# A change to a kernel

A Trainium2 kernel in Tile. Each change is traced through the code before it is run; then its result is given, and at the end why.

## The inputs

The reference program's inputs, by name, type and shape:

~~~text
L0_attn_x: float32 [8, 1024, 256]
L0_attn_w_qkv: float32 [768, 256]
L0_attn_w_proj: float32 [256, 256]
L0_attn_b_proj: float32 [256]
L0_ffn_gate_w: float32 [16, 256]
L0_ffn_gate_b: float32 [16]
L0_ffn_We1: float32 [16, 256, 128]
L0_ffn_be1: float32 [16, 128]
L0_ffn_We2: float32 [16, 128, 256]
L0_ffn_be2: float32 [16, 256]
L0_ffn_We3: float32 [16, 256, 128]
L0_ffn_be3: float32 [16, 128]
L0_ffn_ws1: float32 [256, 256]
L0_ffn_bs1: float32 [256]
L0_ffn_ws2: float32 [256, 256]
L0_ffn_bs2: float32 [256]
L0_ffn_ws3: float32 [256, 256]
L0_ffn_bs3: float32 [256]
~~~

## The kernel

This version passes the check below. Parts that the changes do not touch are left out, as marked.

~~~python
from contextlib import ExitStack
import concourse.bass as bass
import concourse.tile as tile
from concourse import mybir
from concourse.ap import dram_disjoint_views
from concourse.masks import make_identity
from concourse._compat import with_exitstack
F32 = mybir.dt.float32
I32 = mybir.dt.int32
BF16 = mybir.dt.bfloat16
U32 = mybir.dt.uint32
AF = mybir.ActivationFunctionType
ALU = mybir.AluOpType
AX = mybir.AxisListType
PSUM = bass.MemoryType.PSUM
P = 128
BIG = 3.0e38
LN_EPS = 1e-5
ATTN_EPS = 1.1920928955078125e-07
@with_exitstack
def macaron_kernel(
    ctx: ExitStack,
    tc: tile.TileContext,
    x: bass.AP,
    w_qkT: bass.AP,
    w_v: bass.AP,
    w_projT: bass.AP,
    b_proj: bass.AP,
    gate_wT: bass.AP,
    gate_b: bass.AP,
    wexp: bass.AP,
    be2: bass.AP,
    ws1: bass.AP,
    ws2: bass.AP,
    ws3: bass.AP,
    bs2: bass.AP,
    bcol: bass.AP,
    out: bass.AP,
):
    nc = tc.nc
    B, N, D = x.shape
    E = wexp.shape[1]
    WROW = wexp.shape[2]
    HD = 16
    H = D // HD
    NT = N // P
    NC = D // P
    NS = ws1.shape[1] // P
    TB = 512
    TPB = TB // P
    NB = N // TB
    NG = 4
    EPG = E // NG
    T = B * N
    K = 2
    RB = 256
# ... lines 57 to 68 stand in the diff
    ps_h = ctx.enter_context(tc.tile_pool(name="ps_h", bufs=2, space=PSUM))
    ps_y = ctx.enter_context(tc.tile_pool(name="ps_y", bufs=2, space=PSUM))
# ... lines 71 to 81 stand in the diff
        for i in range(pieces):
            nc.sync.dma_start(
                out=xt[:, i * n : (i + 1) * n, :], in_=src[:, i * n : (i + 1) * n, :]
            )
        return xt
    xs = {0: load_x(0, x_v[0], 4)}
    gwT = wp.tile([P, NC, E], F32, name="gwT")
# ... lines 89 to 94 stand in the diff
    ws3_sb = wp.tile([P, NC, NS * P], F32, name="ws3_sb")
    ws2_sb = wp.tile([P, NS, D], F32, name="ws2_sb")
    nc.scalar.dma_start(out=ws1_sb[:], in_=ws1.rearrange("(c p) i -> p c i", p=P))
    nc.scalar.dma_start(out=ws3_sb[:], in_=ws3.rearrange("(c p) i -> p c i", p=P))
    nc.scalar.dma_start(out=ws2_sb[:], in_=ws2.rearrange("(s p) d -> p s d", p=P))
    hb2 = const.tile([P, D], F32, name="hb2")
    nc.sync.dma_start(out=hb2[:], in_=bs2.partition_broadcast(P))
# ... lines 102 to 110 stand in the diff
    def load_late_weights():
# ... lines 112 to 118 stand in the diff
    ident = const.tile([P, P], F32, name="ident")
# ... lines 120 to 130 stand in the diff
        out=headmask[:], in_=headmask[:], pattern=[[-HD, P // HD], [0, HD]],
        compare_op=ALU.is_ge, fill=0.0, base=0, channel_multiplier=1,
    )
    nc.gpsimd.affine_select(
        out=headmask[:], in_=headmask[:], pattern=[[HD, P // HD], [0, HD]],
        compare_op=ALU.is_ge, fill=0.0, base=HD - 1, channel_multiplier=-1,
    )
    mask2d = headmask.rearrange("p h d -> p (h d)")
    ones = const.tile([P, P], F32, name="ones")
    nc.gpsimd.memset(ones[:], 1.0)
    nlow = const.tile([P, P], F32, name="nlow")
    nc.gpsimd.memset(nlow[:], -1.0)
    nc.gpsimd.affine_select(
        out=nlow[:], in_=nlow[:], pattern=[[-1, P]], compare_op=ALU.is_ge, fill=0.0,
        base=0, channel_multiplier=1,
    )
# ... lines 147 to 195 stand in the diff
        )
        nc.vector.tensor_tensor(
            oh, oh, rev[:, E - n : E].unsqueeze(1).to_broadcast([P, NT, n]), ALU.mult
        )
        nc.vector.tensor_reduce(mx[:], oh, axis=AX.X, op=ALU.max)
# ... lines 201 to 230 stand in the diff
        nc.vector.tensor_tensor(
            pr[:], pg[:], sm[:].unsqueeze(2).to_broadcast([P, NT, E]), ALU.subtract
        )
        nc.scalar.activation(pr[:], pr[:], AF.Exp)
        nc.vector.tensor_reduce(sm[:], pr[:], axis=AX.X, op=ALU.add)
        nc.vector.reciprocal(sm[:], sm[:])
# ... lines 237 to 242 stand in the diff
        )
        pairs = sc.rearrange("p j (q two) -> p (j q) two", two=2)
        npair = NT * E // 2
        hi = rp.tile([P, npair], F32, tag="hi", name=f"hi_{name}")
# ... lines 247 to 251 left out
        gs = rp.tile([P, NT, NG], F32, tag="gs", name=f"gs_{name}")
        g2 = rp.tile([P, NT * NG], F32, tag="g2", name=f"g2_{name}")
        l2 = rp.tile([P, NT * NG], F32, tag="l2", name=f"l2_{name}")
        gsv = gs.rearrange("p j g -> p (j g)")
        nc.vector.tensor_tensor(l2[:], lv[:, :, 0], lv[:, :, 1], ALU.max)
        nc.vector.tensor_tensor(g2[:], hv[:, :, 0], hv[:, :, 1], ALU.min)
# ... lines 258 to 277 stand in the diff
            sel.rearrange("p e j -> p j e"), oh[:, :, 0, :], oh[:, :, 1, :], ALU.add
        )
        nc.vector.tensor_tensor_scan(
            cum.rearrange("p e j -> p (e j)"), scanm.rearrange("p e j -> p (e j)"),
            sel.rearrange("p e j -> p (e j)"), 0.0, ALU.mult, ALU.add,
        )
        pr_ = ps_m.tile([P, E * NT + E], F32, tag="m", name=f"prk_{name}")
        nc.tensor.matmul(
            pr_[:, 0 : E * NT], nlow[:], sel.rearrange("p e j -> p (e j)"),
            start=True, stop=False,
        )
        nc.tensor.matmul(
            pr_[:, 0 : E * NT], ones[:], cum.rearrange("p e j -> p (e j)"),
            start=False, stop=True,
        )
# ... lines 293 to 338 stand in the diff
                min_val=0, max_val=E * CAP - RB,
                skip_runtime_bounds_check_because="counts of rows are at most all tokens",
            )
            for e in range(e0, e0 + VL):
# ... lines 343 to 425 stand in the diff
            pt = ps_m.tile([P, NC, RB], F32, tag="m", name=f"pxg_{which}_{i}")
            for s in range(NR):
                for c in range(NC):
                    nc.tensor.transpose(
                        pt[:, c, s * P : (s + 1) * P], xg[:, s, c * P : (c + 1) * P], ident[:]
                    )
            xgT = mid.tile([P, NC, RB], F32, tag="u2", name=f"xgT_{which}_{i}", bufs=3)
            nc.scalar.copy(xgT[:], pt[:])
            p1 = ps_h.tile([P, RB], F32, tag="p1", name=f"q1_{which}_{i}")
            p3 = ps_h.tile([P, RB], F32, tag="p3", name=f"q3_{which}_{i}")
            for pt_, o in ((p1, 0), (p3, NC * P)):
                for c in range(NC):
                    nc.tensor.matmul(
                        pt_[:], wc[:, o + c * P : o + (c + 1) * P], xgT[:, c, :],
                        start=(c == 0), stop=(c == NC - 1),
                    )
            h = mid.tile([P, RB], F32, tag="hb", name=f"hb_{which}_{i}", bufs=2)
            o = 2 * NC * P + D
            nc.scalar.activation(h[:], p1[:], AF.Silu, bias=wc[:, o : o + 1])
# ... lines 445 to 479 stand in the diff
                p3 = ps_h.tile([P, TB], F32, tag="p3", name=f"p3_{name}_{nb}_{s}")
# ... lines 481 to 487 stand in the diff
                nc.scalar.activation(h[:], p1[:], AF.Silu, bias=bc[:, s : s + 1])
                nc.vector.scalar_tensor_tensor(
                    h[:], p3[:], bc[:, NS + s : NS + s + 1], h[:], ALU.add, ALU.mult
                )
                hs.append(h)
                yield
            for t0 in range(0, TPB, 2):
                py = ps_y.tile([P, 2, D], F32, tag="y", name=f"py_{name}_{nb}_{t0}")
                for t in (t0, t0 + 1):
                    for s in range(NS):
                        nc.tensor.matmul(
                            py[:, t - t0, :], hs[s][:, t * P : (t + 1) * P], ws2_sb[:, s, :],
                            start=(s == 0), stop=(s == NS - 1),
                        )
                j = nb * TPB + t0
                nc.vector.scalar_tensor_tensor(
# ... lines 504 to 577 stand in the diff
            for c in range(NC):
                nc.tensor.matmul(
                    pcx[:], wv_sb[:, c, c2 * P : (c2 + 1) * P],
                    gs[:, c, c2 * P : (c2 + 1) * P], start=(c == 0), stop=(c == NC - 1),
                )
            nc.vector.tensor_tensor(cm[:, c2, :], pcx[:], mask2d, ALU.mult)
        mm = big.tile([P, NC, D], F32, tag="wc", name=f"mm_{b}", bufs=2)
        for c2 in range(NC):
            pm = ps_y.tile([P, D], F32, tag="y", name=f"pm_{b}_{c2}")
# ... lines 587 to 670 stand in the diff
    import concourse.bacc as _bacc
    from concourse.bass_utils import run_bass_kernel_spmd as _run
    a = {k: _np.asarray(v) for k, v in inputs.items()}
    f = lambda n: a["L0_ffn_" + n]
    E, NS = f("be1").shape[0], f("bs1").shape[0] // P
    D = f("We1").shape[1]
    by_chunk = lambda w: w.reshape(E, D // P, P, P).transpose(2, 0, 1, 3).reshape(P, E, -1)
    wexp = _np.concatenate(
        [
            by_chunk(f("We1")), by_chunk(f("We3")), f("We2").transpose(1, 0, 2),
            f("be1").T[:, :, None], f("be3").T[:, :, None],
        ],
        axis=2,
    )
    bcol = _np.concatenate([f("bs1").reshape(NS, P).T, f("bs3").reshape(NS, P).T], axis=1)
    w_qkv = a["L0_attn_w_qkv"]
    given = {
        "x": a["L0_attn_x"],
        "w_qkT": w_qkv[: 2 * D].T,
        "w_v": w_qkv[2 * D :].T,
        "w_projT": a["L0_attn_w_proj"].T,
        "b_proj": a["L0_attn_b_proj"],
        "gate_wT": f("gate_w").T,
        "gate_b": f("gate_b"),
        "wexp": wexp,
        "be2": f("be2"),
# ... lines 697 to 704 left out
    for name, v in given.items():
        v = _np.ascontiguousarray(v)
        arrays[f"in_{name}_dram"] = v
        args.append(
            nc.dram_tensor(
                f"in_{name}_dram", v.shape, mybir.dt.from_np(v.dtype), kind="ExternalInput"
            ).ap()
        )
    args.append(nc.dram_tensor("out_0_dram", _SHAPE, F32, kind="ExternalOutput").ap())
# ... lines 714 to 717 left out
~~~

## The check

Each version is built for the chip and then run in the instruction-level simulator with its race detector on. The run must end, and the outputs must be finite and agree with the reference within bounds. A version can fail by a data race, a semaphore race, a deadlock, NaN or inf, wrong values, a read of memory that it has not written, or a refusal by the build. The simulator fills memory that was never written with NaN and refuses most reads of bytes that still belong to an earlier tile. Tile gives a tile its slot at its first write; tiles of one tag take their slots in the order in which the code first writes them, while other ready work may be reordered; a deadlock over slots is found when the kernel is built.

## Change 1, to the kernel above

~~~diff
--- before.py
+++ after.py
@@ -57,12 +57,15 @@
     NR = RB // P
     NBLK = (K * T) // RB + E - 1
     CAP = T + RB
+    DR = D + 8
+    SKIP = 1 << 24
+    HT = TPB
     VL = 8
     NBP = -(-NBLK // VL) * VL
     MB = T // RB
     const = ctx.enter_context(tc.tile_pool(name="const", bufs=1))
     wp = ctx.enter_context(tc.tile_pool(name="weights", bufs=1))
-    xpool = ctx.enter_context(tc.tile_pool(name="xres", bufs=3))
+    xpool = ctx.enter_context(tc.tile_pool(name="xres", bufs=4))
     big = ctx.enter_context(tc.tile_pool(name="big", bufs=3))
     mid = ctx.enter_context(tc.tile_pool(name="mid", bufs=3))
     rp = ctx.enter_context(tc.tile_pool(name="route", bufs=1))
@@ -71,11 +74,13 @@
     ps_m = ctx.enter_context(tc.tile_pool(name="ps_m", bufs=2, space=PSUM))
     x_v = x.rearrange("b (p j) d -> b p j d", p=P)
     out_v = out.rearrange("b (p j) d -> b p j d", p=P)
-    xs_d = tc.dram_tile([E * CAP, D], F32, name="xs_d")
-    ys_d = tc.dram_tile([NBLK * RB, D], F32, name="ys_d")
+    xs_d = tc.dram_tile([E * CAP + RB, DR], F32, name="xs_d")
+    xs_views = dram_disjoint_views(xs_d, B * NT * K + E + 1)
+    ys_d = tc.dram_tile([K * T, D], F32, name="ys_d")
+    ys_views = dram_disjoint_views(ys_d, NBLK * NR)
+    ys_v = ys_d.rearrange("(k b p j) d -> k b p j d", k=K, b=B, p=P)
     xk_d = [tc.dram_tile([P, NT, D], F32, name=f"xk_{b}") for b in range(B)]
-    xt_d = [tc.dram_tile([P, NC, N], F32, name=f"xt_{b}") for b in range(B)]
-    xs_views = dram_disjoint_views(xs_d, B * NT * K + E)
+    xt_d = [tc.dram_tile([NB, P, NC, TB], F32, name=f"xt_{b}") for b in range(B)]
     def load_x(b, src, pieces=1):
         xt = xpool.tile([P, NT, D], F32, tag="x", name=f"x_{b}")
         n = NT // pieces
@@ -89,6 +94,7 @@
     nc.sync.dma_start(out=gwT[:], in_=gate_wT.rearrange("(c p) e -> p c e", p=P))
     gb = const.tile([P, E], F32, name="gb")
     nc.sync.dma_start(out=gb[:], in_=gate_b.partition_broadcast(P))
+    xs[1] = load_x(1, x_v[1], 2)
     bc = const.tile([P, 2 * NS], F32, name="bc")
     nc.sync.dma_start(out=bc[:], in_=bcol)
     ws1_sb = wp.tile([P, NC, NS * P], F32, name="ws1_sb")
@@ -102,9 +108,7 @@
     nc.vector.tensor_scalar(hb2[:], hb2[:], 0.5, None, ALU.mult)
     bpj = const.tile([P, D], F32, name="bpj")
     nc.sync.dma_start(out=bpj[:], in_=b_proj.partition_broadcast(P))
-    xs[1] = load_x(1, x_v[1])
     wall = wp.tile([P, E, WROW], F32, name="wall")
-    b2all = wp.tile([P, E, D], F32, name="b2all")
     wqk_sb = wp.tile([P, NC, 2 * D], F32, name="wqk_sb")
     wv_sb = wp.tile([P, NC, D], F32, name="wv_sb")
     wproj_sb = wp.tile([P, NC, D], F32, name="wproj_sb")
@@ -112,7 +116,6 @@
         for g in range(4):
             es = slice(g * E // 4, (g + 1) * E // 4)
             nc.sync.dma_start(out=wall[:, es, :], in_=wexp[:, es, :])
-            nc.sync.dma_start(out=b2all[:, es, :], in_=be2[es].partition_broadcast(P))
         nc.sync.dma_start(out=wqk_sb[:], in_=w_qkT.rearrange("(c p) f -> p c f", p=P))
         nc.sync.dma_start(out=wv_sb[:], in_=w_v.rearrange("(c p) f -> p c f", p=P))
         nc.sync.dma_start(out=wproj_sb[:], in_=w_projT.rearrange("(c p) f -> p c f", p=P))
@@ -120,11 +123,24 @@
     make_identity(nc, ident[:])
     eps_ln = const.tile([P, 1], F32, name="eps_ln")
     nc.gpsimd.memset(eps_ln[:], LN_EPS)
-    rev = const.tile([P, E], F32, name="rev")
-    eoff = const.tile([P, E], F32, name="eoff")
-    for e in range(E):
-        nc.gpsimd.memset(rev[:, e : e + 1], float(E - e))
-        nc.gpsimd.memset(eoff[:, e : e + 1], float(e * CAP))
+    def ramp(n, first, step, name):
+        t = const.tile([P, n], F32, name=name)
+        nc.gpsimd.iota(
+            t[:], pattern=[[step, n]], base=first, channel_multiplier=0,
+            allow_small_or_imprecise_dtypes=True,
+        )
+        return t
+    rev = ramp(E, E, -1, "rev")
+    eoff = ramp(E, 0, CAP, "eoff")
+    iblk = ramp(NBP, 0, 1, "iblk")
+    imb = ramp(MB, 0, RB, "imb")
+    gm1 = ramp(NG, -1, 1, "gm1")
+    before = const.tile([P, NG, NG], F32, name="before")
+    nc.gpsimd.memset(before[:], 1.0)
+    nc.gpsimd.affine_select(
+        out=before[:], in_=before[:], pattern=[[-1, NG], [1, NG]],
+        compare_op=ALU.is_gt, fill=0.0, base=0, channel_multiplier=0,
+    )
     headmask = const.tile([P, P // HD, HD], F32, name="headmask")
     nc.gpsimd.memset(headmask[:], 1.0)
     nc.gpsimd.affine_select(
@@ -147,49 +163,48 @@
     scanm = const.tile([P, E, NT], F32, name="scanm")
     nc.gpsimd.memset(scanm[:], 1.0)
     nc.gpsimd.memset(scanm[:, :, 0:1], 0.0)
-    iblk = const.tile([P, NBP], F32, name="iblk")
-    nc.gpsimd.iota(
-        iblk[:], pattern=[[1, NBP]], base=0, channel_multiplier=0,
-        allow_small_or_imprecise_dtypes=True,
-    )
-    imb = const.tile([P, MB], F32, name="imb")
-    nc.gpsimd.iota(
-        imb[:], pattern=[[RB, MB]], base=0, channel_multiplier=0,
-        allow_small_or_imprecise_dtypes=True,
-    )
-    def layernorm(xt, name):
+    def half(tag, shape, name, dtype=F32):
+        bufs = {"xn": 8, "xnT": 6, "k": 2}[tag]
+        return big.tile(shape, dtype, tag=tag, name=name, bufs=bufs)
+    def layernorm(xt, name, res, width):
         mv = rp.tile([P, NT, 2], F32, tag="mv", name=f"mv_{name}", bufs=2)
         for j in range(NT):
             st = rp.tile([P, 6], F32, tag="st", name=f"st_{name}_{j}", bufs=4)
             nc.vector.bn_stats(out=st[:], in_=xt[:, j, :])
             nc.vector.bn_aggr(out=mv[:, j, :], in_=st[:])
+            if j % 2:
+                yield
         rstd = rp.tile([P, NT], F32, tag="rstd", name=f"rstd_{name}", bufs=2)
         nc.scalar.activation(rstd[:], mv[:, :, 1], AF.Sqrt, bias=eps_ln[:])
         nc.vector.reciprocal(rstd[:], rstd[:])
         nmr = rp.tile([P, NT], F32, tag="nmr", name=f"nmr_{name}", bufs=2)
         nc.vector.scalar_tensor_tensor(nmr[:], mv[:, :, 0], -1.0, rstd[:], ALU.mult, ALU.mult)
-        xn = big.tile([P, NT, D], F32, tag="xn", name=f"xn_{name}", bufs=2)
-        for j in range(NT):
-            nc.scalar.activation(
-                xn[:, j, :], xt[:, j, :], AF.Identity, bias=nmr[:, j : j + 1],
-                scale=rstd[:, j : j + 1],
-            )
-        return xn
-    def transposed(xn, name):
-        xnT = big.tile([P, NC, N], F32, tag="xnT", name=f"xnT_{name}", bufs=3)
         for nb in range(NB):
+            xn = half("xn", [P, HT, width], f"xn_{name}_{nb}")
+            for t in range(HT):
+                j = nb * HT + t
+                nc.scalar.activation(
+                    xn[:, t, 0:D], xt[:, j, :], AF.Identity, bias=nmr[:, j : j + 1],
+                    scale=rstd[:, j : j + 1],
+                )
+            res.append(xn)
+            yield
+    def transposed(xns, name, res):
+        for nb, xn in enumerate(xns):
+            xnT = half("xnT", [P, NC, TB], f"xnT_{name}_{nb}")
             for c in range(NC):
                 pt = ps_m.tile([P, TPB, P], F32, tag="m", name=f"pt_{name}_{nb}_{c}")
                 for t in range(TPB):
                     nc.tensor.transpose(
-                        pt[:, t, :], xn[:, nb * TPB + t, c * P : (c + 1) * P], ident[:]
+                        pt[:, t, :], xn[:, t, c * P : (c + 1) * P], ident[:]
                     )
-                nc.scalar.copy(
-                    xnT[:, c, nb * TB : (nb + 1) * TB], pt.rearrange("p t n -> p (t n)")
-                )
-        return xnT
+                nc.scalar.copy(xnT[:, c, :], pt.rearrange("p t n -> p (t n)"))
+            res.append(xnT)
+            yield
+    def tile_of(halves, c, j):
+        return halves[j // HT][:, c, (j % HT) * P : (j % HT + 1) * P]
     def pick_first_max(vals, n, name, oh):
-        mx = rp.tile([P, NT], F32, tag=f"mx{n}", name=f"mx_{name}")
+        mx = rp.tile([P, NT], F32, tag="mx", name=f"mx_{name}")
         nc.vector.tensor_reduce(mx[:], vals, axis=AX.X, op=ALU.max)
         nc.vector.tensor_tensor(
             oh, vals, mx[:].unsqueeze(2).to_broadcast([P, NT, n]), ALU.is_equal
@@ -201,30 +216,20 @@
         nc.vector.tensor_tensor(
             oh, oh, mx[:].unsqueeze(2).to_broadcast([P, NT, n]), ALU.is_equal
         )
-    def pick_top2(vals, n, name, oh1, oh2):
-        pick_first_max(vals, n, f"{name}a", oh1)
-        rest = rp.tile([P, NT, n], F32, tag=f"rest{n}", name=f"rest_{name}")
-        nc.vector.scalar_tensor_tensor(rest[:], oh1, -BIG, vals, ALU.mult, ALU.add)
-        pick_first_max(rest[:], n, f"{name}b", oh2)
-    class Route:
-        pass
-    def new_route(which):
-        r = Route()
-        r.oh = rp.tile([P, B * NT, K, E], BF16, tag="oh", name=f"oh_{which}")
-        r.row = rp.tile([P, B * NT, K], F32, tag="row", name=f"row_{which}")
-        r.cw = rp.tile([P, B * NT, K], F32, tag="cw", name=f"cw_{which}", bufs=2)
-        r.base = rp.tile([P, E], F32, tag="base", name=f"base_{which}", bufs=2)
-        nc.gpsimd.tensor_copy(r.base[:], eoff[:])
-        return r
-    def route(r, which, b, xnT):
+    def new_base(which):
+        base = rp.tile([P, E], F32, tag="base", name=f"base_{which}", bufs=2)
+        nc.gpsimd.tensor_copy(base[:], eoff[:])
+        return base
+    def route(base, which, b, xns, xnT):
         name = f"{which}_{b}"
         pg = ps_m.tile([P, NT, E], F32, tag="m", name=f"pg_{name}")
         for j in range(NT):
             for c in range(NC):
                 nc.tensor.matmul(
-                    pg[:, j, :], xnT[:, c, j * P : (j + 1) * P], gwT[:, c, :],
+                    pg[:, j, :], tile_of(xnT, c, j), gwT[:, c, :],
                     start=(c == 0), stop=(c == NC - 1),
                 )
+        yield
         sm = rp.tile([P, NT], F32, tag="sm", name=f"sm_{name}")
         pr = rp.tile([P, NT, E], F32, tag="pr", name=f"pr_{name}")
         nc.vector.tensor_reduce(sm[:], pg[:], axis=AX.X, op=ALU.max)
@@ -237,6 +242,7 @@
         nc.vector.tensor_tensor(
             pr[:], pr[:], sm[:].unsqueeze(2).to_broadcast([P, NT, E]), ALU.mult
         )
+        yield
         sc = rp.tile([P, NT, E], F32, tag="sc", name=f"sc_{name}")
         nc.vector.tensor_tensor(
             sc[:], pr[:], gb[:].unsqueeze(1).to_broadcast([P, NT, E]), ALU.add
@@ -258,20 +264,36 @@
         nc.vector.tensor_tensor(g2[:], g2[:], l2[:], ALU.max)
         nc.vector.tensor_tensor(gsv, hv[:, :, 0], hv[:, :, 1], ALU.max)
         nc.vector.tensor_tensor(gsv, gsv, g2[:], ALU.add)
-        ka = rp.tile([P, NT, NG], F32, tag="ka", name=f"ka_{name}")
-        kb = rp.tile([P, NT, NG], F32, tag="kb", name=f"kb_{name}")
-        pick_top2(gs[:], NG, f"g_{name}", ka[:], kb[:])
-        nc.vector.tensor_tensor(ka[:], ka[:], kb[:], ALU.add)
-        nc.vector.tensor_scalar(ka[:], ka[:], BIG, -BIG, ALU.mult, ALU.add)
+        yield
+        cg = rp.tile([P, NT, NG, NG], F32, tag="cg", name=f"cg_{name}")
+        nc.vector.tensor_tensor(
+            cg[:], gs[:].unsqueeze(3).to_broadcast([P, NT, NG, NG]),
+            gs[:].unsqueeze(2).to_broadcast([P, NT, NG, NG]), ALU.is_ge,
+        )
+        nc.vector.tensor_tensor(
+            cg[:], cg[:], before[:].unsqueeze(1).to_broadcast([P, NT, NG, NG]), ALU.mult
+        )
+        won = rp.tile([P, NT, NG], F32, tag="won", name=f"won_{name}")
+        lost = rp.tile([P, NT, NG], F32, tag="lost", name=f"lost_{name}")
+        nc.vector.tensor_reduce(lost[:], cg.rearrange("p j a g -> p j g a"), axis=AX.X, op=ALU.add)
+        nc.vector.tensor_reduce(won[:], cg[:], axis=AX.X, op=ALU.add)
+        nc.vector.tensor_tensor(lost[:], lost[:], won[:], ALU.subtract)
+        nc.vector.tensor_tensor(
+            lost[:], lost[:], gm1[:].unsqueeze(1).to_broadcast([P, NT, NG]), ALU.is_ge
+        )
         scv = sc.rearrange("p j (g e) -> p (j g) e", e=EPG)
-        nc.vector.tensor_tensor(
-            scv, scv,
-            ka.rearrange("p j g -> p (j g)").unsqueeze(2).to_broadcast([P, NT * NG, EPG]),
-            ALU.add,
-        )
-        js = slice(b * NT, (b + 1) * NT)
-        oh = r.oh[:, js]
-        pick_top2(sc[:], E, f"e_{name}", oh[:, :, 0, :], oh[:, :, 1, :])
+        nc.vector.scalar_tensor_tensor(
+            scv,
+            lost.rearrange("p j g -> p (j g)").unsqueeze(2).to_broadcast([P, NT * NG, EPG]),
+            -BIG, scv, ALU.mult, ALU.add,
+        )
+        yield
+        oh = rp.tile([P, NT, K, E], F32, tag="oh", name=f"oh_{name}")
+        rest = rp.tile([P, NT, E], F32, tag="rest", name=f"rest_{name}")
+        pick_first_max(sc[:], E, f"{name}a", oh[:, :, 0, :])
+        nc.vector.scalar_tensor_tensor(rest[:], oh[:, :, 0, :], -BIG, sc[:], ALU.mult, ALU.add)
+        yield
+        pick_first_max(rest[:], E, f"{name}b", oh[:, :, 1, :])
         sel = rp.tile([P, E, NT], F32, tag="sel", name=f"sel_{name}")
         cum = rp.tile([P, E, NT], F32, tag="cum", name=f"cum_{name}")
         nc.vector.tensor_tensor(
@@ -293,46 +315,61 @@
         nc.tensor.matmul(
             pr_[:, E * NT : E * NT + E], ones[:], cum[:, :, NT - 1], start=True, stop=True
         )
+        yield
+        tmp2 = rp.tile([P, NT, K, E], F32, tag="tmp", name=f"tmpw_{name}")
+        nc.vector.tensor_tensor(
+            tmp2[:], oh[:], pr[:].unsqueeze(2).to_broadcast([P, NT, K, E]), ALU.mult
+        )
+        cw = rp.tile([P, NT, K], F32, tag="cw", name=f"cw_{name}", bufs=2)
+        nc.vector.tensor_reduce(cw[:], tmp2[:], axis=AX.X, op=ALU.add)
         rk = rp.tile([P, E, NT], F32, tag="rk", name=f"rk_{name}")
         nc.vector.tensor_tensor(
             rk[:], pr_[:, 0 : E * NT].rearrange("p (e j) -> p e j", j=NT),
-            r.base[:].unsqueeze(2).to_broadcast([P, E, NT]), ALU.add,
-        )
-        nc.vector.tensor_tensor(
-            r.base[:], r.base[:], pr_[:, E * NT : E * NT + E], ALU.add
-        )
+            base[:].unsqueeze(2).to_broadcast([P, E, NT]), ALU.add,
+        )
+        nc.vector.tensor_tensor(base[:], base[:], pr_[:, E * NT : E * NT + E], ALU.add)
         tmp = rp.tile([P, NT, K, E], F32, tag="tmp", name=f"tmp_{name}")
         nc.vector.tensor_tensor(
-            tmp[:], oh,
+            tmp[:], oh[:],
             rk.rearrange("p e j -> p j e").unsqueeze(2).to_broadcast([P, NT, K, E]),
             ALU.mult,
         )
-        nc.vector.tensor_reduce(r.row[:, js, :], tmp[:], axis=AX.X, op=ALU.add)
+        row = rp.tile([P, NT, K], F32, tag="row", name=f"row_{name}")
+        nc.vector.tensor_reduce(row[:], tmp[:], axis=AX.X, op=ALU.add)
         rowi = rp.tile([P, NT, K], I32, tag="rowi", name=f"rowi_{name}", bufs=2)
-        nc.vector.tensor_copy(rowi[:], r.row[:, js, :])
-        tmp2 = rp.tile([P, NT, K, E], F32, tag="tmp", name=f"tmp2_{name}")
-        nc.vector.tensor_tensor(
-            tmp2[:], oh, pr[:].unsqueeze(2).to_broadcast([P, NT, K, E]), ALU.mult
-        )
-        nc.vector.tensor_reduce(r.cw[:, js, :], tmp2[:], axis=AX.X, op=ALU.add)
-        nc.vector.tensor_scalar(r.cw[:, js, :], r.cw[:, js, :], 0.5, None, ALU.mult)
-        return rowi
-    def dispatch(b, xn, rowi):
-        for j in range(NT):
-            for k in range(K):
-                v = xs_views[(b * NT + j) * K + k]
-                nc.gpsimd.indirect_dma_start(
-                    out=v[:, :],
-                    out_offset=bass.IndirectOffsetOnAxis(ap=rowi[:, j, k : k + 1], axis=0),
-                    in_=xn[:, j, :], in_offset=None,
-                )
-    def block_map(r, which):
-        cnt = rp.tile([P, E], F32, tag="cnt", name=f"cnt_{which}")
-        nc.vector.tensor_tensor(cnt[:], r.base[:], eoff[:], ALU.subtract)
+        nc.vector.tensor_copy(rowi[:], row[:])
+        yield
+        for k in range(K):
+            for nb in range(NB):
+                xn = xns[nb]
+                js = slice(nb * HT, (nb + 1) * HT)
+                nc.gpsimd.iota(
+                    xn[:, :, D : D + 1].bitcast(I32), pattern=[[1, HT], [0, 1]],
+                    base=k * T + b * N + nb * HT, channel_multiplier=NT,
+                )
+                nc.gpsimd.tensor_scalar(
+                    xn[:, :, D + 1 : D + 2], cw[:, js, k : k + 1], 0.5, None, ALU.mult
+                )
+                for t in range(HT):
+                    j = nb * HT + t
+                    v = xs_views[(b * NT + j) * K + k]
+                    nc.gpsimd.indirect_dma_start(
+                        out=v[:, :],
+                        out_offset=bass.IndirectOffsetOnAxis(
+                            ap=rowi[:, j, k : k + 1], axis=0
+                        ),
+                        in_=xn[:, t, :], in_offset=None,
+                    )
+                yield
+    def block_map(base, which):
         last = rp.tile([1, E], I32, tag="last", name=f"last_{which}")
-        nc.vector.tensor_copy(last[:], r.base[0:1, :])
-        zeros = big.tile([P, NR, D], F32, tag="wc", name=f"zeros_{which}", bufs=2)
-        nc.gpsimd.memset(zeros[:], 0.0)
+        nc.vector.tensor_copy(last[:], base[0:1, :])
+        fill = big.tile([P, NR, DR], F32, tag="wc", name=f"fill_{which}", bufs=2)
+        nc.gpsimd.memset(fill[:], 0.0)
+        nc.gpsimd.iota(
+            fill[:, :, D : D + 1].bitcast(I32), pattern=[[0, NR], [0, 1]], base=SKIP,
+            channel_multiplier=0,
+        )
         for e0 in range(0, E, VL):
             _, lv = nc.values_load_multi_w_load_instructions(
                 last[0:1, e0 : e0 + VL], engines=[mybir.EngineType.SP],
@@ -343,83 +380,74 @@
                 v = xs_views[B * NT * K + e]
                 nc.sync.dma_start(
                     out=v[bass.ds(lv[e - e0], RB), :].rearrange("(p s) d -> p s d", s=NR),
-                    in_=zeros[:],
-                )
-        big_ = mid.tile([P, E, MB], F32, tag="u1", bufs=4, name=f"nbt_{which}")
-        nc.vector.tensor_tensor(
-            big_[:], cnt[:].unsqueeze(2).to_broadcast([P, E, MB]),
-            imb[:].unsqueeze(1).to_broadcast([P, E, MB]), ALU.is_gt,
-        )
-        nb_ = rp.tile([P, E], F32, tag="nb", name=f"nb_{which}")
+                    in_=fill[:],
+                )
+        v = xs_views[B * NT * K + E]
+        nc.sync.dma_start(
+            out=v[E * CAP : E * CAP + RB, :].rearrange("(p s) d -> p s d", s=NR), in_=fill[:]
+        )
+        cnt = rp.tile([1, E], F32, tag="cnt", name=f"cnt_{which}")
+        nc.vector.tensor_tensor(cnt[:], base[0:1, :], eoff[0:1, :], ALU.subtract)
+        big_ = half("xn", [1, E, MB], f"more_{which}")
+        nc.vector.tensor_tensor(
+            big_[:], cnt[:].unsqueeze(2).to_broadcast([1, E, MB]),
+            imb[0:1, :].unsqueeze(1).to_broadcast([1, E, MB]), ALU.is_gt,
+        )
+        nb_ = rp.tile([1, E], F32, tag="nb", name=f"nb_{which}")
         nc.vector.tensor_reduce(nb_[:], big_[:], axis=AX.X, op=ALU.add)
-        end = rp.tile([P, E], F32, tag="end", name=f"end_{which}")
-        nc.vector.tensor_tensor_scan(end[:], ones[:, 0:E], nb_[:], 0.0, ALU.mult, ALU.add)
-        cmp_ = big.tile([1, NBP, E], F32, tag="kq", bufs=1, name=f"cmp_{which}")
+        end = rp.tile([1, E], F32, tag="end", name=f"end_{which}")
+        nc.vector.tensor_tensor_scan(end[:], ones[0:1, 0:E], nb_[:], 0.0, ALU.mult, ALU.add)
+        cmp_ = half("xn", [1, NBP, E], f"after_{which}", BF16)
         nc.vector.tensor_tensor(
             cmp_[:], iblk[0:1, :].unsqueeze(2).to_broadcast([1, NBP, E]),
-            end[0:1, :].unsqueeze(1).to_broadcast([1, NBP, E]), ALU.is_ge,
+            end[:].unsqueeze(1).to_broadcast([1, NBP, E]), ALU.is_ge,
         )
         ev = rp.tile([1, NBP], F32, tag="ev", name=f"ev_{which}")
         rv = rp.tile([1, NBP], F32, tag="rv", name=f"rv_{which}")
         ok = rp.tile([1, NBP], F32, tag="ok", name=f"ok_{which}")
         nc.vector.tensor_reduce(ev[:], cmp_[:], axis=AX.X, op=ALU.add)
         nc.vector.tensor_tensor(
-            cmp_[:], cmp_[:], nb_[0:1, :].unsqueeze(1).to_broadcast([1, NBP, E]), ALU.mult
+            cmp_[:], cmp_[:], nb_[:].unsqueeze(1).to_broadcast([1, NBP, E]), ALU.mult
         )
         nc.vector.tensor_reduce(rv[:], cmp_[:], axis=AX.X, op=ALU.add)
         nc.vector.tensor_scalar(ok[:], ev[:], float(E), float(RB), ALU.is_lt, ALU.mult)
-        nc.vector.tensor_scalar(ev[:], ev[:], float(E - 1), None, ALU.min)
         nc.vector.tensor_tensor(rv[:], iblk[0:1, :], rv[:], ALU.subtract)
         nc.vector.tensor_tensor(rv[:], rv[:], ok[:], ALU.mult)
-        r.emap = rp.tile([1, NBP], I32, tag="emap", name=f"emap_{which}", bufs=2)
-        nc.vector.tensor_copy(r.emap[:], ev[:])
         nc.vector.scalar_tensor_tensor(rv[:], ev[:], float(CAP), rv[:], ALU.mult, ALU.add)
-        r.rmap = rp.tile([1, NBP], I32, tag="rmap", name=f"rmap_{which}", bufs=2)
-        nc.vector.tensor_copy(r.rmap[:], rv[:])
-        shift = rp.tile([P, E], F32, tag="shift", name=f"shift_{which}", bufs=2)
-        nc.vector.tensor_tensor(shift[:], end[:], nb_[:], ALU.subtract)
-        nc.vector.scalar_tensor_tensor(
-            shift[:], shift[:], float(RB), eoff[:], ALU.mult, ALU.subtract
-        )
-        r.shift = shift
-        r.ypos = rp.tile([P, B * NT, K], I32, tag="ypos", name=f"ypos_{which}", bufs=2)
-    def out_rows(r, which, b):
-        js = slice(b * NT, (b + 1) * NT)
-        tmp = rp.tile([P, NT * K, E], F32, tag="tmp", name=f"tmpy_{which}_{b}")
-        nc.vector.tensor_tensor(
-            tmp[:], r.oh[:, js].rearrange("p j k e -> p (j k) e"),
-            r.shift[:].unsqueeze(1).to_broadcast([P, NT * K, E]), ALU.mult,
-        )
-        yp = rp.tile([P, NT * K], F32, tag="yp", name=f"yp_{which}_{b}")
-        nc.vector.tensor_reduce(yp[:], tmp[:], axis=AX.X, op=ALU.add)
-        nc.vector.tensor_tensor(
-            r.ypos[:, js, :].rearrange("p j k -> p (j k)"), yp[:],
-            r.row[:, js, :].rearrange("p j k -> p (j k)"), ALU.add,
-        )
-    def blocks(r, which):
+        rmap = rp.tile([1, NBP], I32, tag="rmap", name=f"rmap_{which}", bufs=2)
+        nc.vector.tensor_copy(rmap[:], rv[:])
+        nc.vector.tensor_scalar(ev[:], ev[:], float(E - 1), None, ALU.min)
+        emap = rp.tile([1, NBP], I32, tag="emap", name=f"emap_{which}", bufs=2)
+        nc.vector.tensor_copy(emap[:], ev[:])
+        return emap, rmap
+    def blocks(maps, which):
+        emap, rmap = maps
         evals, rvals = {}, {}
         st = {}
+        ENG = mybir.EngineType
         def load(i):
             if i % VL == 0:
                 _, evals[i // VL] = nc.values_load_multi_w_load_instructions(
-                    r.emap[0:1, i : i + VL], engines=[mybir.EngineType.Pool],
+                    emap[0:1, i : i + VL], engines=[ENG.SP, ENG.DVE],
                     min_val=0, max_val=E - 1,
                     skip_runtime_bounds_check_because="block_map clamps it",
                 )
                 _, rvals[i // VL] = nc.values_load_multi_w_load_instructions(
-                    r.rmap[0:1, i : i + VL], engines=[mybir.EngineType.SP],
-                    min_val=0, max_val=E * CAP - RB,
+                    rmap[0:1, i : i + VL], engines=[ENG.SP],
+                    min_val=0, max_val=E * CAP,
                     skip_runtime_bounds_check_because="block_map clamps it",
                 )
             ev, rv = evals[i // VL][i % VL], rvals[i // VL][i % VL]
-            xg = mid.tile([P, NR, D], F32, tag="u1", name=f"xg_{which}_{i}", bufs=4)
+            xg = mid.tile([P, NR, DR], F32, tag="u1", name=f"xg_{which}_{i}", bufs=5)
             nc.sync.dma_start(
                 out=xg[:], in_=xs_d[bass.ds(rv, RB), :].rearrange("(p s) d -> p s d", s=NR)
             )
+            b2c = mid.tile([P, D], F32, tag="b2c", name=f"b2c_{which}_{i}", bufs=2)
+            nc.sync.dma_start(
+                out=b2c[:], in_=be2[bass.ds(ev, 1), :].to_broadcast([P, D])
+            )
             wc = big.tile([P, WROW], F32, tag="wc", name=f"wc_{which}_{i}", bufs=2)
-            nc.gpsimd.tensor_copy(wc[:].unsqueeze(1), wall[:, bass.ds(ev, 1), :])
-            b2c = mid.tile([P, D], F32, tag="b2c", name=f"b2c_{which}_{i}", bufs=2)
-            nc.gpsimd.tensor_copy(b2c[:].unsqueeze(1), b2all[:, bass.ds(ev, 1), :])
+            nc.vector.tensor_copy(wc[:].unsqueeze(1), wall[:, bass.ds(ev, 1), :])
             st[i] = (xg, wc, b2c)
         def first(i):
             xg, wc, b2c = st[i]
@@ -445,35 +473,45 @@
             nc.vector.scalar_tensor_tensor(
                 h[:], p3[:], wc[:, o + 1 : o + 2], h[:], ALU.add, ALU.mult
             )
-            st[i] = (h, wc, b2c)
+            st[i] = (xg, h, wc, b2c)
         def second(i):
-            h, wc, b2c = st.pop(i)
+            xg, h, wc, b2c = st.pop(i)
             py = ps_y.tile([P, NR, D], F32, tag="y", name=f"qy_{which}_{i}")
+            yo = mid.tile([P, NR, D], F32, tag="u3", name=f"yo_{which}_{i}", bufs=3)
             for s in range(NR):
                 nc.tensor.matmul(
                     py[:, s, :], h[:, s * P : (s + 1) * P],
                     wc[:, 2 * NC * P : 2 * NC * P + D], start=True, stop=True,
                 )
-            yo = mid.tile([P, NR, D], F32, tag="u3", name=f"yo_{which}_{i}", bufs=2)
-            nc.vector.tensor_tensor(
-                yo[:], py[:], b2c[:].unsqueeze(1).to_broadcast([P, NR, D]), ALU.add
-            )
-            nc.sync.dma_start(
-                out=ys_d[i * RB : (i + 1) * RB, :].rearrange("(p s) d -> p s d", s=NR),
-                in_=yo[:],
-            )
+            for s in range(NR):
+                nc.scalar.activation(
+                    yo[:, s, :], py[:, s, :], AF.Copy, scale=xg[:, s, D + 1 : D + 2]
+                )
+                nc.vector.scalar_tensor_tensor(
+                    yo[:, s, :], b2c[:], xg[:, s, D + 1 : D + 2], yo[:, s, :],
+                    ALU.mult, ALU.add,
+                )
+                nc.gpsimd.indirect_dma_start(
+                    out=ys_views[i * NR + s][:, :],
+                    out_offset=bass.IndirectOffsetOnAxis(
+                        ap=xg[:, s, D : D + 1].bitcast(I32), axis=0
+                    ),
+                    in_=yo[:, s, :], in_offset=None,
+                    bounds_check=K * T - 1, oob_is_err=False,
+                )
         for i in range(NBLK):
             load(i)
             first(i)
             if i >= 1:
                 second(i - 1)
-            if i < B:
-                out_rows(r, which, i)
             yield
         second(NBLK - 1)
     def shared_units(xt, xnT, name):
         for nb in range(NB):
-            cols = slice(nb * TB, (nb + 1) * TB)
+            nc.vector.tensor_tensor(
+                xt[:, nb * HT : (nb + 1) * HT, :], xt[:, nb * HT : (nb + 1) * HT, :],
+                hb2[:].unsqueeze(1).to_broadcast([P, HT, D]), ALU.add,
+            )
             hs = []
             for s in range(NS):
                 p1 = ps_h.tile([P, TB], F32, tag="p1", name=f"p1_{name}_{nb}_{s}")
@@ -481,7 +519,7 @@
                 for pt, w in ((p1, ws1_sb), (p3, ws3_sb)):
                     for c in range(NC):
                         nc.tensor.matmul(
-                            pt[:], w[:, c, s * P : (s + 1) * P], xnT[:, c, cols],
+                            pt[:], w[:, c, s * P : (s + 1) * P], xnT[nb][:, c, :],
                             start=(c == 0), stop=(c == NC - 1),
                         )
                 h = mid.tile([P, TB], F32, tag="u2", name=f"hs_{name}_{nb}_{s}", bufs=3)
@@ -504,74 +542,75 @@
                     xt[:, j : j + 2, :], py[:], 0.5, xt[:, j : j + 2, :], ALU.mult, ALU.add
                 )
                 yield
-    def combine(r, which, b, xt):
+    def combine(which, b, xt):
+        for j in range(0, NT, 2):
+            for k in range(K):
+                y = mid.tile([P, 2, D], F32, tag="u1", name=f"y_{which}_{b}_{j}_{k}", bufs=5)
+                nc.sync.dma_start(out=y[:], in_=ys_v[k, b, :, j : j + 2, :])
+                nc.vector.tensor_tensor(
+                    xt[:, j : j + 2, :], xt[:, j : j + 2, :], y[:], ALU.add
+                )
+            yield
+    def attention(b, xt, axn, axnT):
+        kh, qh = [], []
+        ks = mid.tile([P, NB, D], F32, tag="u3", name=f"ks_{b}", bufs=3)
+        pgs = [
+            ps_h.tile([P, D], F32, tag="p3", name=f"pgs_{b}_{c}") for c in range(NC)
+        ]
+        nc.vector.tensor_tensor(
+            xt[:], xt[:], bpj[:].unsqueeze(1).to_broadcast([P, NT, D]), ALU.add
+        )
         for j in range(NT):
-            g = mid.tile([P, K, D], F32, tag="u1", name=f"g_{which}_{b}_{j}", bufs=4)
-            for k in range(K):
-                nc.gpsimd.indirect_dma_start(
-                    out=g[:, k, :], out_offset=None, in_=ys_d[:, :],
-                    in_offset=bass.IndirectOffsetOnAxis(
-                        ap=r.ypos[:, b * NT + j, k : k + 1], axis=0
-                    ),
-                )
-            for k in range(K):
-                nc.vector.scalar_tensor_tensor(
-                    xt[:, j, :], g[:, k, :], r.cw[:, b * NT + j, k : k + 1], xt[:, j, :],
-                    ALU.mult, ALU.add,
-                )
-            yield
-    def add_bias(xt, bias):
-        nc.gpsimd.tensor_tensor(
-            xt[:], xt[:], bias[:].unsqueeze(1).to_broadcast([P, NT, D]), ALU.add
-        )
-    def attention(b, xt):
-        axn = layernorm(xt, f"a{b}")
-        add_bias(xt, bpj)
-        axnT = transposed(axn, f"a{b}")
-        yield
-        kq = big.tile([P, NT, 2 * D], F32, tag="kq", name=f"kq_{b}", bufs=1)
-        for j in range(NT):
-            pk = ps_h.tile([P, 2 * D], F32, tag="p1", name=f"pk_{b}_{j}")
+            nb, t = divmod(j, HT)
+            if t == 0:
+                kh.append(half("k", [P, HT, D], f"k_{b}_{nb}"))
+                qh.append(half("xn", [P, HT, D], f"q_{b}_{nb}"))
+            pk = ps_h.tile([P, 2, D], F32, tag="p1", name=f"pk_{b}_{j}")
             for c in range(NC):
                 nc.tensor.matmul(
-                    pk[:], axnT[:, c, j * P : (j + 1) * P], wqk_sb[:, c, :],
+                    pk.rearrange("p k d -> p (k d)"), tile_of(axnT, c, j), wqk_sb[:, c, :],
                     start=(c == 0), stop=(c == NC - 1),
                 )
-            nc.scalar.activation(kq[:, j, :], pk[:], AF.Relu)
+            nc.scalar.activation(kh[nb][:, t, :], pk[:, 1, :], AF.Relu)
+            nc.scalar.activation(qh[nb][:, t, :], pk[:, 0, :], AF.Relu)
+            for c in range(NC):
+                nc.tensor.matmul(
+                    pgs[c][:], axn[nb][:, t, c * P : (c + 1) * P], kh[nb][:, t, :],
+                    start=(j == 0), stop=(j == NT - 1),
+                )
+            if t == HT - 1:
+                nc.vector.tensor_reduce(
+                    ks[:, nb, :], kh[nb].rearrange("p j d -> p d j"), axis=AX.X, op=ALU.add
+                )
             yield
-        ks = mid.tile([P, D], F32, tag="b2c", name=f"ks_{b}", bufs=2)
-        nc.vector.tensor_reduce(
-            ks[:], kq[:, :, D : 2 * D].rearrange("p j d -> p d j"), axis=AX.X, op=ALU.add
-        )
         pks = ps_y.tile([P, D], F32, tag="y", name=f"pks_{b}")
-        nc.tensor.matmul(pks[:], ones[:], ks[:], start=True, stop=True)
+        for nb in range(NB):
+            nc.tensor.matmul(
+                pks[:], ones[:], ks[:, nb, :], start=(nb == 0), stop=(nb == NB - 1)
+            )
         ksb = mid.tile([P, D], F32, tag="b2c", name=f"ksb_{b}", bufs=2)
         nc.scalar.copy(ksb[:], pks[:])
         gs = big.tile([P, NC, D], F32, tag="wc", name=f"gsum_{b}", bufs=2)
         for c in range(NC):
-            pgs = ps_h.tile([P, D], F32, tag="p3", name=f"pgs_{b}_{c}")
-            for j in range(NT):
-                nc.tensor.matmul(
-                    pgs[:], axn[:, j, c * P : (c + 1) * P], kq[:, j, D : 2 * D],
-                    start=(j == 0), stop=(j == NT - 1),
-                )
-            nc.scalar.copy(gs[:, c, :], pgs[:])
+            nc.scalar.copy(gs[:, c, :], pgs[c][:])
+        yield
+        qT = []
+        for nb in range(NB):
+            den = rp.tile([P, HT, H], F32, tag="den", name=f"den_{b}_{nb}", bufs=2)
+            qk = half("k", [P, HT, D], f"qk_{b}_{nb}")
+            nc.vector.tensor_tensor(
+                qk[:], qh[nb][:], ksb[:].unsqueeze(1).to_broadcast([P, HT, D]), ALU.mult
+            )
+            nc.vector.tensor_reduce(
+                den[:], qk.rearrange("p j (h d) -> p j h d", d=HD), axis=AX.X, op=ALU.add
+            )
+            nc.vector.tensor_scalar(den[:], den[:], ATTN_EPS, None, ALU.add)
+            nc.vector.reciprocal(den[:], den[:])
+            qv = qh[nb].rearrange("p j (h d) -> p j h d", d=HD)
+            nc.vector.tensor_tensor(
+                qv, qv, den[:].unsqueeze(3).to_broadcast([P, HT, H, HD]), ALU.mult
+            )
             yield
-        den = rp.tile([P, NT, H], F32, tag="den", name=f"den_{b}")
-        qs = big.tile([P, NT, D], F32, tag="xn", name=f"qs_{b}", bufs=2)
-        nc.vector.tensor_tensor(
-            qs[:], kq[:, :, 0:D], ksb[:].unsqueeze(1).to_broadcast([P, NT, D]), ALU.mult
-        )
-        nc.vector.tensor_reduce(
-            den[:], qs.rearrange("p j (h d) -> p j h d", d=HD), axis=AX.X, op=ALU.add
-        )
-        nc.vector.tensor_scalar(den[:], den[:], ATTN_EPS, None, ALU.add)
-        nc.vector.reciprocal(den[:], den[:])
-        nc.vector.tensor_tensor(
-            qs.rearrange("p j (h d) -> p (j h) d", d=HD),
-            kq[:, :, 0:D].rearrange("p j (h d) -> p j h d", d=HD),
-            den[:].unsqueeze(3).to_broadcast([P, NT, H, HD]), ALU.mult,
-        )
         cm = mid.tile([P, NC, P], F32, tag="hb", name=f"cm_{b}", bufs=2)
         for c2 in range(NC):
             pcx = ps_h.tile([P, P], F32, tag="p3", name=f"pcx_{b}_{c2}")
@@ -587,84 +626,104 @@
             nc.tensor.matmul(pm[:], cm[:, c2, :], wproj_sb[:, c2, :], start=True, stop=True)
             nc.scalar.copy(mm[:, c2, :], pm[:])
         yield
-        qT = transposed(qs, f"q{b}")
-        yield
+        yield from transposed(qh, f"q{b}", qT)
         for j in range(0, NT, 2):
             pp = ps_y.tile([P, 2, D], F32, tag="y", name=f"pp_{b}_{j}")
             for t in range(2):
                 for c in range(NC):
                     nc.tensor.matmul(
-                        pp[:, t, :], qT[:, c, (j + t) * P : (j + t + 1) * P], mm[:, c, :],
+                        pp[:, t, :], tile_of(qT, c, j + t), mm[:, c, :],
                         start=(c == 0), stop=(c == NC - 1),
                     )
             nc.vector.tensor_tensor(xt[:, j : j + 2, :], pp[:], xt[:, j : j + 2, :], ALU.add)
             yield
-    def prepare(r, which, b, res):
-        xt = xs[b]
-        xn = layernorm(xt, f"f{which}_{b}")
-        add_bias(xt, hb2)
-        yield
-        xnT = transposed(xn, f"f{which}_{b}")
-        res[b] = xnT
-        yield
-        rowi = route(r, which, b, xnT)
-        yield
-        dispatch(b, xn, rowi)
-        yield
     def run(*gens):
-        live = list(gens)
+        live = [g for g in gens if g is not None]
         while live:
             for g in list(live):
                 if next(g, StopIteration) is StopIteration:
                     live.remove(g)
-    LATE = 2
-    xnTs = {}
-    r0 = new_route(0)
-    run(prepare(r0, 0, 0, xnTs))
-    load_late_weights()
-    for b in range(B):
-        gens = []
-        if b + 2 < B:
-            xs[b + 2] = load_x(b + 2, x_v[b + 2])
-        if b + 1 < B:
-            gens.append(prepare(r0, 0, b + 1, xnTs))
-        if b < B - LATE:
-            gens.append(shared_units(xs[b], xnTs.pop(b), f"s0_{b}"))
-        run(*gens)
+    xns, xnTs = {}, {}
+    def normed(which, b):
+        xns[b], xnTs[b] = [], []
+        yield from layernorm(xs[b], f"f{which}_{b}", xns[b], DR)
+        yield from transposed(xns[b], f"f{which}_{b}", xnTs[b])
+    LATE = 3
+    base = new_base(0)
+    for r in range(B + 1):
+        if r == 1:
+            load_late_weights()
+        if 2 <= r + 1 < B:
+            xs[r + 1] = load_x(r + 1, x_v[r + 1])
+        s = r - 2
+        run(
+            normed(0, r) if r < B else None,
+            route(base, 0, r - 1, xns.pop(r - 1), xnTs[r - 1]) if r >= 1 else None,
+            shared_units(xs[s], xnTs.pop(s), f"s0_{s}") if 0 <= s < B - LATE else None,
+        )
+        if 0 <= s < B - LATE:
+            nc.sync.dma_start(out=xk_d[s][:], in_=xs.pop(s)[:])
+    maps = block_map(base, 0)
+    for s in range(B - LATE, B - 1):
+        run(shared_units(xs[s], xnTs.pop(s), f"s0_{s}"))
+        nc.sync.dma_start(out=xk_d[s][:], in_=xs.pop(s)[:])
+    run(blocks(maps, 0))
+    s = B - 1
+    late = shared_units(xs[s], xnTs.pop(s), f"s0_{s}")
+    base = new_base(1)
+    axns = {}
+    def begin(b):
+        yield from combine(0, b, xs[b])
+        axns[b] = ([], [])
+        yield from layernorm(xs[b], f"a{b}", axns[b][0], D)
+        yield from transposed(axns[b][0], f"a{b}", axns[b][1])
+    def finish(b):
+        yield from normed(1, b)
         if b < B - LATE:
             nc.sync.dma_start(out=xk_d[b][:], in_=xs.pop(b)[:])
-    block_map(r0, 0)
-    run(shared_units(xs[B - 2], xnTs.pop(B - 2), f"s0_{B - 2}"))
-    nc.sync.dma_start(out=xk_d[B - 2][:], in_=xs.pop(B - 2)[:])
-    run(blocks(r0, 0))
-    late = shared_units(xs[B - 1], xnTs.pop(B - 1), f"s0_{B - 1}")
-    r1 = new_route(1)
-    def middle(b):
-        yield from combine(r0, 0, b, xs[b])
-        yield from attention(b, xs[b])
-        yield from prepare(r1, 1, b, xnTs)
-        if b < B - 1:
-            nc.sync.dma_start(out=xk_d[b][:], in_=xs.pop(b)[:])
-            nc.sync.dma_start(out=xt_d[b][:], in_=xnTs.pop(b)[:])
+            for nb in range(NB):
+                nc.sync.dma_start(out=xt_d[b][nb], in_=xnTs[b][nb][:])
+        yield from route(base, 1, b, xns.pop(b), xnTs[b])
     xs[0] = load_x(0, xk_d[0])
-    for b in range(B):
-        if b + 1 < B - 1:
-            xs[b + 1] = load_x(b + 1, xk_d[b + 1])
-        run(middle(b), *([late] if b == 0 else []))
-    block_map(r1, 1)
-    run(shared_units(xs[B - 1], xnTs.pop(B - 1), f"s1_{B - 1}"))
-    run(blocks(r1, 1))
-    order = [B - 1, *range(B - 1)]
-    for n, b in enumerate(order):
-        gens = []
-        if b < B - 1:
-            xs[b] = load_x(b, xk_d[b])
-            xnT = big.tile([P, NC, N], F32, tag="xnT", name=f"xnTr_{b}", bufs=3)
-            nc.sync.dma_start(out=xnT[:], in_=xt_d[b][:])
-            gens.append(shared_units(xs[b], xnT, f"s1_{b}"))
-        gens.append(combine(r1, 1, b, xs[b]))
-        run(*gens)
-        nc.sync.dma_start(out=out_v[b], in_=xs.pop(b)[:])
+    xs[1] = load_x(1, xk_d[1])
+    for r in range(B + 2):
+        if 2 <= r + 1 < B - 1:
+            xs[r + 1] = load_x(r + 1, xk_d[r + 1])
+        s = r - 3
+        run(
+            finish(r - 2) if r >= 2 else None,
+            attention(r - 1, xs[r - 1], *axns.pop(r - 1)) if 1 <= r <= B else None,
+            begin(r) if r < B else None,
+            late if r == 0 else None,
+            shared_units(xs[s], xnTs.pop(s), f"s1_{s}") if s >= B - LATE else None,
+        )
+        if r == 0:
+            nc.sync.dma_start(out=xk_d[B - 1][:], in_=xs.pop(B - 1)[:])
+        if r == B - 2:
+            xs[B - 1] = load_x(B - 1, xk_d[B - 1])
+    maps = block_map(base, 1)
+    s = B - 1
+    run(shared_units(xs[s], xnTs.pop(s), f"s1_{s}"))
+    def reload(b):
+        xs[b] = load_x(b, xk_d[b])
+        xnTs[b] = []
+        for nb in range(NB):
+            xnT = half("xnT", [P, NC, TB], f"xnTr_{b}_{nb}")
+            nc.sync.dma_start(out=xnT[:], in_=xt_d[b][nb])
+            xnTs[b].append(xnT)
+    reload(0)
+    run(blocks(maps, 1))
+    late = list(range(B - LATE, B))
+    for b in range(B - LATE):
+        if b + 1 < B - LATE:
+            reload(b + 1)
+        run(
+            shared_units(xs[b], xnTs.pop(b), f"s1_{b}"),
+            combine(1, late[0], xs[late[0]]) if late else None,
+            combine(1, b, xs[b]),
+        )
+        for o in (late.pop(0), b) if late else (b,):
+            nc.sync.dma_start(out=out_v[o], in_=xs.pop(o)[:])
 _SHAPE = (8, 1024, 256)
 def kernel(**inputs):
     import numpy as _np
~~~

### Trace

1. The diff, hunk by hunk.
- Constants: `DR = D + 8`, `SKIP = 1 << 24`, `HT = TPB`; `xres` goes from 3 to 4 slots.
- DRAM: `xs_d` becomes `[E * CAP + RB, DR]` with one more view, `ys_d` becomes `[K * T, D]` with `ys_views` and `ys_v`, and `xt_d` is split in halves.
- `b2all` is removed; `xs[1]` loads earlier; `ramp`, `gm1` and `before` are added.
- `layernorm` and `transposed` become generators over half tiles: tag `xn` 8 slots, `xnT` 6, `k` 2.
- `route`: group choice by comparison, `oh` in F32, index and weight written into `xn`, dispatch inlined.
- `block_map`: fill rows carry `SKIP`, with an extra fill block and single-partition maps.
- `blocks`: `b2c` comes by DMA, `wc` is copied on VectorE, output is scattered.
- `combine` uses plain loads; `attention` holds two `pgs` banks; the driver runs in rounds.

2. Shapes. `_SHAPE` gives B=8, N=1024, D=256, so NT=8, NC=2, NB=2, HT=4, DR=264. `hv[:, :, 0], hv[:, :, 1]` means two pairs per group, so EPG=4 and E=16. NBLK = 64+15 = 79, NBP=80, MB=32, CAP=8448.

3. Group choice. `before` keeps a<g. `won` counts later groups that a group matches or beats; `lost` counts earlier groups that match or beat it. Rank is lost + (3-g) - won, and rank>=2 equals lost-won >= g-1, which is `gm1`. Dropped scores become about -3e38, and `rest` adds -BIG only to a picked finite score, so no overflow arises.

4. Block map. An unused block has `ev` = 16 and `ok` = 0, so `rmap` is 16*CAP, computed before `ev` is clamped. That block reads rows E*CAP to E*CAP+255, the extra fill. `xs_views` has 128+16+1 = 145 entries and the last index used is 144. BF16 `cmp_` holds integers up to 32, which is exact.

5. Scatter. Token rows are k*8192 + b*1024 + nb*4 + p*8 + t, which matches `(k b p j)` with j = nb*4+t. Each of the 16384 rows is written once. Fill rows hold 2^24, above `bounds_check=K * T - 1`, and are dropped. Reads through `ys_v` are on the parent tile, not on one disjoint view.

6. Slots of `xres`. Round r of the first phase holds r-2, r-1, r, r+1: four. The second phase holds the same four. At the end 5, 6, 7 and 0 are held and `reload(1)` is a fifth. It waits for the store of 5, which needs no new `x` slot, so it resolves.

7. Slots of `xnT`. In round 7 of the second phase, `finish(5)`, `begin(7)` and `qT` of 6 take six once `axnT` of 6 is free after its eighth `pk`. Round 8 holds 5, 6 and `qT` of 7: six. The `xn` tag peaks at 2+4+2 = 8. Nothing closes a cycle.

8. Could `pgs` starve `p3`? In round 8, attention(7) holds both `p3` banks while `shared_units(5)` asks for a third. Passing code holds all NS `h` tiles in three `u2` slots, so NS<=3. With the likely NS=2, shared steps 1, 2, 5 and 6 use `p1`; step 6 may block one `p1` slot for want of `u2`, and `pk` of j=7 uses the other. `py` then waits for `p3`, and `pks` waits behind `py` in tag `y`, but `nc.scalar.copy(gs[:, c, :], pgs[c][:])` does not read `pks`, so it can be scheduled first and frees the banks. For NS=2 there is no deadlock.

9. SBUF total in bytes at 32-byte padding, taking NS=2. Constants 5408; weights 63744 (`wall` 49280); `xres` 32768; `big` 33792+24576+8192+6208 = 72768; `mid` 10560+6144+2048+2048+6144 = 26944. `route` is about 10688, counting one left-out 256-byte `lo`. The sum is 212320. The Trainium skill's SBUF page gives 224-16, about 208 KiB or about 212,800, so it fits by about 500. PSUM is 2+2+2+2 = 8 banks.

10. Two accumulation groups open at once? The Trainium skill's PSUM page says `first_mm` clears the bits of a whole bank. `pgs[0]` and `pgs[1]` are separate tiles in separate banks, and `pk` is in `p1`. Each group keeps its bits.

11. Who writes all bytes of `xn` before dispatch? `half` only calls `big.tile`, with no memset. For `xn_f0_0_0`, shape [128, 4, 264], the writers are:
- `xn[:, t, 0:D]`: columns 0 to 255.
- `xn[:, :, D : D + 1].bitcast(I32)`: column 256.
- `xn[:, :, D + 1 : D + 2]`: column 257.
The reader is `in_=xn[:, t, :]`, columns 0 to 263. Columns 258 to 263, 24 bytes per row, have no writer.

12. Is the source narrowed elsewhere? The output is `v[:, :]`, a view of `xs_d` with rows of DR, so 264 elements really move. The first trip is round 1, `route(base, 0, 0, ...)`, k=0, nb=0, t=0, in a slot nothing has filled: a read of unwritten SBUF. A middle trip, b=4 nb=0, is the ninth `xn` tile in an eight-slot tag, and those columns hold an earlier tile's bytes. Last trips are the same; in the second phase the slots also carried D-wide `axn` and `q` tiles.

13. Does the padding reach arithmetic? `xg` is loaded whole, but compute reads 0:D, D and D+1 only. The outputs would therefore be finite even with NaN in the padding. The fault is the read itself, not the value. The fill tile is safe: `memset(fill[:], 0.0)` covers all 264 columns.

14. Other operands. `wc` on VectorE uses `ev` loaded for DVE, and `b2c` on SP uses `ev` loaded for SP. GpSimd touches only SBUF in the `iota` and `tensor_scalar`. The second `iota` into `xn` for k=1 follows reads of k=0 through the same tile, an ordinary tracked dependence.

15. Weighing. Routing, scatter, slots and space close, though space is tight and NS rests on inference. The remaining fault is met on every schedule at the first dispatch: columns D+2 to D+7 of `xn` are read by the indirect DMA with no write. The check counts reads of unwritten memory and of an earlier tile's bytes. The doubt is whether a pure copy of dead padding is refused. Forecast: a read of unwritten memory.

Verdict before the run: it reads memory that it has not written, or goes out of bounds (chance of passing: 35 in 100).

### Result

The version read memory that it had not written, or went out of bounds.

~~~text
RuntimeError: Attempt to read data for sbuf tensor xn_f0_0_0_195 (id: 44) accessed memory that's partially uninitialized
~~~

## Trying a fix

Steps 11 and 12 found this: the message's `xn_f0_0_0_195` (id 44) is the first dispatched half tile, partially uninitialized in columns 258 to 263. `DR = D + 8` made them. Narrowing rows to the two carried fields mends every dispatch and needs no padding writes.

~~~diff
--- before.py
+++ after.py
@@ -58,5 +58,5 @@
     NBLK = (K * T) // RB + E - 1
     CAP = T + RB
-    DR = D + 8
+    DR = D + 2
     SKIP = 1 << 24
     HT = TPB
~~~

With DR = 258 the activations write columns 0 to 255, the `iota` column 256 and the `tensor_scalar` column 257, so `in_=xn[:, t, :]` reads only written bytes. Both `xs_d` and `xg` follow DR, and tiles only shrink. New risk: 1032-byte rows no longer have a 32-byte multiple. The first stop may also have hidden a fault in the scatter with `SKIP`, the weighting of `yo`, or the later rounds. Chance of passing: 77 in 100.

The patched version passed the check.

The pass confirms that rows of two extra columns close the unwritten read and that the narrower rows upset nothing checked, though the patched version was not run on a chip. It cures the fault by leaving out the bytes that had no writer, adding no instruction and no order. It gives up only the change's padded row width of 1056 bytes. No second fault showed. The forecast's risks in the scatter, the weighting and the later rounds did not appear.

## Why change 1 failed

The rule comes from the check: a DMA's read of unwritten SBUF bytes is refused, even when it only copies them. Before the change `xn` was D wide, and the normalising activations filled all of it before dispatch, so the whole-row source was safe.

On a chip the padding would only be carried: `xg` is used at columns 0:D, D and D+1 alone. By the code only the checker objects.

The trace in hindsight. Steps 11 and 12 decided it, and but for one detail they hold: the writers were listed against a full-row reader. Step 13 rightly separated the read from any NaN in the outputs. The detail of step 12 is wrong: at b=4, nb=0 the earlier tile in the slot has the same [128, 4, 264] layout and never wrote its padding either, so those bytes are still unwritten and hold no earlier tile's data. The forecast does not rest on it.

Steps 8 and 9 rested on a guess of NS=2, and step 9 also on a left-out `lo` tile. The failing version was already built and running when it stopped, so its slots and space had passed the build. The patched version passes too, with `xn` and `xg` slightly smaller. The failing run settles the doubt in step 15: reading dead padding is refused. The trace named no second fault, and the patched version showed none.

To carry over. When a row is widened to carry extra fields and a DMA sends whole rows, add up the columns each writer covers and compare the sum with the new width, padding included.
